# A change to a kernel

A Trainium2 kernel in raw Bass. Each change is traced through the code before it is run; then its result is given, and at the end why.

## The inputs

From the reference program:

~~~python
kernel_name = 'mk_decoder_postln_d2_seqx_r8_660d67'
~~~

The reference program's inputs, by name, type and shape:

~~~text
x: float32 [4, 256, 256]
ctx_512: float32 [4, 256, 64]
L0_attn_Wq: float32 [256, 256]
L0_attn_Wk: float32 [64, 256]
L0_attn_Wv: float32 [64, 256]
L0_attn_memory: float32 [64, 64]
L0_attn_memory_norm: float32 [64, 1]
L0_attn_memory_weight: float32 [1]
L0_xattn_Wq: float32 [64, 64]
L0_xattn_Wk: float32 [64, 64]
L0_xattn_gamma_raw: float32 []
L0_ffn_w_gate: float32 [256, 8]
L0_ffn_wi_0: float32 [8, 256, 128]
L0_ffn_wi_1: float32 [8, 256, 128]
L0_ffn_wo: float32 [8, 128, 256]
L1_attn_rms1_w: float32 [256]
L1_attn_rms2_w: float32 [256]
L1_attn_Wq: float32 [256, 1536]
L1_attn_Wk: float32 [256, 1536]
L1_attn_Wv: float32 [256, 3072]
L1_attn_Wa: float32 [256, 32]
L1_attn_Wb: float32 [256, 32]
L1_attn_Wg: float32 [256, 3072]
L1_attn_dt_bias: float32 [32]
L1_attn_A_log: float32 [32]
L1_attn_conv_q_w: float32 [1536, 4]
L1_attn_conv_k_w: float32 [1536, 4]
L1_attn_conv_v_w: float32 [3072, 4]
L1_attn_gnorm_w: float32 [96]
L1_attn_Wo: float32 [3072, 256]
L1_attn_W1: float32 [256, 704]
L1_attn_W3: float32 [256, 704]
L1_attn_W2: float32 [704, 256]
L1_xattn_Wq: float32 [256, 256]
L1_xattn_Wkv_expand: float32 [512, 64]
L1_xattn_Wout: float32 [256, 256]
L1_ffn_router_w: float32 [8, 256]
L1_ffn_shared_gate: float32 [176, 256]
L1_ffn_shared_up: float32 [176, 256]
L1_ffn_shared_down: float32 [256, 176]
L1_ffn_w_gate: float32 [8, 176, 256]
L1_ffn_w_up: float32 [8, 176, 256]
L1_ffn_w_down: float32 [8, 256, 176]
~~~

## The kernel

This version passes the check below. Parts that the changes do not touch are left out, as marked.

~~~python
import numpy as np
import concourse.bass as bass
from concourse import mybir
from contextlib import ExitStack
F32 = mybir.dt.float32
BF16 = mybir.dt.bfloat16
ALU = mybir.AluOpType
ACT = mybir.ActivationFunctionType
AX = mybir.AxisListType
P = 128
B, S, D = 4, 256, 256
N = B * S
NT = N // P
ST = S // P
DC = D // P
DCTX = 64
LN_EPS = 1e-5
class Steps:
    def __init__(self, eng, sem, passed):
        self.eng, self.sem, self.passed, self.base, self.k = eng, sem, passed, 0, 0
    def done(self, ins):
        ins.then_inc(self.sem, 1)
        self.k += 1
    def wait(self, alone=False):
        self.eng.wait_ge(self.sem, self.base + self.k)
        if alone:
            self.eng.sem_inc(self.passed, 1)
    def enter(self, i, per):
        self.before, self.per = self.base + self.k, per
        self.base, self.k = self.before + i * per, 0
    def leave(self, trips):
        assert self.k == self.per, (self.k, self.per)
        self.base, self.k = self.before + trips * self.per, 0
def build(nc, A, out, stages=6, start=0):
    ctx = ExitStack()
    with ctx:
        def sb(name, shape, dt=F32):
            return ctx.enter_context(nc.sbuf_tensor(name, shape, dt))
        def sem(name):
            return ctx.enter_context(nc.semaphore(name))
        ARENA = 26 * 1024
        arena = sb("arena", [P, ARENA])
        arena_at = [0]
        def wk(name, shape, dt=F32):
            n = int(np.prod(shape[1:]))
            words = -(-n // (2 if dt == BF16 else 1))
            words += words % 2
            ap = arena[0:shape[0], arena_at[0]:arena_at[0] + words]
            arena_at[0] += words
            assert arena_at[0] <= ARENA, (name, arena_at[0])
            ap = (ap.bitcast(BF16) if dt == BF16 else ap)[:, 0:n]
            dims = " ".join(f"d{i}" for i in range(1, len(shape)))
            return ap.rearrange(f"p ({dims}) -> p {dims}", **{f"d{i}": shape[i] for i in range(1, len(shape))})
        bank = [ctx.enter_context(nc.psum_tensor(f"bank{i}", [P, 512], F32)) for i in range(8)]
# ... lines 55 to 93 left out
        def rstd_act(act, layer):
            act.wait_ge(var_ready, layer)
            act.activation(rstd[:, :], rstd[:, :], ACT.Sqrt).then_inc(rstd_ready, 1)
        def transpose_x_pe(pe, layer):
            for half in range(2):
                for c in range(DC):
                    for j in range(4):
                        t = 4 * half + j
                        if c == 0:
                            pe.wait_ge(ln_done, NT * layer + t + 1)
                        ins = pe.transpose(bank[4 + 2 * c + half][:, j * P:(j + 1) * P],
                                           x_tok[:, t, c * P:(c + 1) * P], ident[:, :])
                    ins.then_inc(xT_blocks, 1)
        def store_xT_act(act, layer):
            n = 0
            for half in range(2):
                for c in range(DC):
                    n += 1
                    act.wait_ge(xT_blocks, 4 * layer + n)
                    act.activation(x_T[:, c, half * 512:(half + 1) * 512], bank[4 + 2 * c + half][:, :],
                                   ACT.Copy).then_inc(xT_ready, 1)
        arena_at[0] = 0
        NQ, NH, DH = 4, 8, 8
        DKV = NH * DH
        SCALE0 = float(1.0 / np.sqrt(np.float32(DH)))
        HC, GR = 3, 32
        QC = -(-NH // HC)
        QW = QC * P
        MW = DKV + 1
        a0_wq = wk("a0_wq", [P, DC, QW])
        a0_wk = wk("a0_wk", [P, DC, QW])
        a0_wv = wk("a0_wv", [P, DC, DKV])
        a0_mem = wk("a0_mem", [P, QC, NQ * MW])
        a0_w = sb("a0_w", [P, 4])
        a0_kscale = sb("a0_kscale", [P, HC])
        a0_kone = sb("a0_kone", [P, HC])
        a0_qtok = wk("a0_qtok", [P, NT, QW])
        a0_qA = wk("a0_qA", [P, QC, N])
        a0_km = wk("a0_km", [P, NH, N])
        a0_vx = wk("a0_vx", [P, NT, NH, GR])
        a0_elu = wk("a0_elu", [P, QC, N])
        neg_at = arena_at[0]
        a0_neg = wk("a0_neg", [P, QC, N])
        neg_end, arena_at[0] = arena_at[0], neg_at
        PB = 6
        a0_pT = wk("a0_pT", [P, PB, 2 * S])
        arena_at[0] = max(neg_end, arena_at[0])
        a0_qm = wk("a0_qm", [P, 2, S])
        a0_oT = wk("a0_oT", [P, S])
        a0_den = wk("a0_den", [P, NT, NQ])
        a0_ri = wk("a0_ri", [P, ST * NQ, HC])
        a0_o = wk("a0_o", [P, 2, ST * NQ, HC * DH])
        a0_loaded = sem("a0_loaded")
        a0_masks = sem("a0_masks")
        a0_vx_set = sem("a0_vx_set")
        a0_proj = sem("a0_proj")
        a0_act_stored = sem("a0_act_stored")
        a0_dve_stored = sem("a0_dve_stored")
        a0_exp = sem("a0_exp")
        a0_min = sem("a0_min")
        a0_elu_ready = sem("a0_elu_ready")
        a0_memdot = sem("a0_memdot")
        a0_mem_read = sem("a0_mem_read")
        a0_scores = sem("a0_scores")
        a0_max = sem("a0_max")
        a0_qm_blocks = sem("a0_qm_blocks")
        a0_qm_ready = sem("a0_qm_ready")
        a0_scores_T = sem("a0_scores_T")
        a0_probs = sem("a0_probs")
        a0_out = sem("a0_out")
        a0_oT_ready = sem("a0_oT_ready")
        a0_o_blocks = sem("a0_o_blocks")
        a0_o_read = sem("a0_o_read")
        a0_o_added = sem("a0_o_added")
        CHUNKS = [(b, c, min(HC, NH - HC * c)) for b in range(B) for c in range(QC)]
        UNITS = [(x, hl, g) for x, (b, c, nh) in enumerate(CHUNKS) for hl in range(nh) for g in range(NQ)]
        NU = len(UNITS)
        first_of = [min(u for u in range(NU) if UNITS[u][0] == x) for x in range(len(CHUNKS))]
        end_of = first_of[1:] + [NU]
        RU, LAG = 3, 6
        ROUNDS0 = -(-NU // RU) + LAG + 2
        def round_units(r):
            return [u for u in range(RU * r, RU * r + RU) if 0 <= u < NU]
        def chunks_ending(r):
            return [x for x in range(len(CHUNKS)) if end_of[x] - 1 in round_units(r)]
        def mem_tiles(r):
            return [t for t in (2 * r - 2, 2 * r - 1) if 0 <= t < NT]
        PROJ = {n: i + 1 for i, n in enumerate(
            "k00 k01 q0 q1 k10 k11 q2 q3 k20 k21 q4 q5 q6 q7 v qA0 qA1 qA2 qA3 qA4 qA5".split())}
        ACT_STORED = {n: i + 1 for i, n in enumerate(
            "q0 k10 k11 q2 k20 k21 q4 q6 qA0 qA1 qA2 qA3 qA4 qA5".split())}
        DVE_STORED = {n: i + 1 for i, n in enumerate("k00 k01 q1 q3 q5 q7 v".split())}
        def attn0_sync(sp):
            for dst, src in ((a0_wk[:, :, :], A["a0_wkP"].rearrange("(c p) a g h d -> p c (a g h d)", p=P)),
                             (a0_wq[:, :, :], A["a0_wqP"].rearrange("(c p) a g h d -> p c (a g h d)", p=P)),
                             (a0_wv[:, :, :], A["a0_wvT"].rearrange("(c p) n -> p c n", p=P)),
                             (a0_mem[:, :, :], A["a0_memP"].rearrange("g h d a k n -> (g h d) a (k n)")),
                             (a0_w[:, 0:1], A["a0_mw"].partition_broadcast(P))):
                sp.dma_start(dst, src).then_inc(a0_loaded, 16)
        def attn0_pe(pe):
            pe.wait_ge(a0_loaded, 16 * 5)
            def project_k(c):
                for half in range(2):
                    for i in range(DC):
                        ins = pe.matmul(bank[2 * c + half][:, :], a0_wk[:, i, c * P:(c + 1) * P],
                                        x_T[:, i, half * 512:(half + 1) * 512], start=(i == 0), stop=(i == DC - 1))
                    ins.then_inc(a0_proj, 1)
            def project_q(t):
                if t >= 2 and t % 2:
                    pe.wait_ge(a0_dve_stored, DVE_STORED[f"q{t - 2}"])
                elif t >= 2:
                    pe.wait_ge(a0_act_stored, ACT_STORED[f"q{t - 2}"])
                for i in range(DC):
                    ins = pe.matmul(bank[6 + t % 2][:, 0:QW], x_T[:, i, t * P:(t + 1) * P], a0_wq[:, i, :],
                                    start=(i == 0), stop=(i == DC - 1))
                ins.then_inc(a0_proj, 1)
            project_k(0)
            project_q(0)
            project_q(1)
            project_k(1)
            project_q(2)
            project_q(3)
            project_k(2)
            for t in range(4, NT):
                project_q(t)
            pe.wait_ge(a0_dve_stored, DVE_STORED["k00"])
            for t in range(NT):
                for i in range(DC):
                    ins = pe.matmul(bank[0][:, t * DKV:(t + 1) * DKV], x_T[:, i, t * P:(t + 1) * P], a0_wv[:, i, :],
                                    start=(i == 0), stop=(i == DC - 1))
            ins.then_inc(a0_proj, 1)
            for half in range(2):
                pe.wait_ge(a0_dve_stored, DVE_STORED["q7" if half else "q3"])
                pe.wait_ge(a0_act_stored, ACT_STORED["q6" if half else "q2"])
                for c in range(QC):
                    for j in range(4):
                        ins = pe.transpose(bank[1 + 3 * half + c][:, j * P:(j + 1) * P],
                                           a0_qtok[:, 4 * half + j, c * P:(c + 1) * P], ident[:, :])
                    ins.then_inc(a0_proj, 1)
            pe.wait_ge(a0_act_stored, ACT_STORED["qA5"])
            pe.wait_ge(a0_dve_stored, DVE_STORED["v"])
            def scores(u):
                x, hl, g = UNITS[u]
                b, c, nh = CHUNKS[x]
                r = slice(GR * g, GR * g + GR)
                if u >= RU:
                    pe.wait_ge(a0_max, u - RU + 1)
                for st in range(ST):
                    ins = pe.matmul(bank[u % RU][:, st * S:(st + 1) * S],
                                    a0_qA[r, c, b * S + st * P:b * S + (st + 1) * P],
                                    a0_km[r, HC * c + hl, b * S:(b + 1) * S], start=True, stop=True)
                ins.then_inc(a0_scores, 1)
            def memory_dots(t):
                if t == 0:
                    pe.wait_ge(a0_elu_ready, 1)
                if t >= 3:
                    pe.wait_ge(a0_mem_read, t - 2)
                for c in range(QC):
                    ins = pe.matmul(bank[3 + t % 3][:, 0:NQ * MW], a0_elu[:, c, t * P:(t + 1) * P], a0_mem[:, c, :],
                                    start=(c == 0), stop=(c == QC - 1))
                ins.then_inc(a0_memdot, 1)
            def max_rows(x, r):
                b, c, nh = CHUNKS[x]
                pe.wait_ge(a0_max, end_of[x])
                if x:
                    pe.wait_ge(a0_qm_ready, x)
                done = sum(len(chunks_ending(i - LAG - 2)) for i in range(r + 1))
                if done:
                    pe.wait_ge(a0_o_read, done)
                for st in range(ST):
                    ins = pe.transpose(bank[7][:, st * P:(st + 1) * P], a0_qtok[:, b * ST + st, c * P:(c + 1) * P],
                                       ident[:, :])
                ins.then_inc(a0_qm_blocks, 1)
            def scores_T(u):
                x, hl, g = UNITS[u]
                b, c, nh = CHUNKS[x]
                r = slice(GR * g, GR * g + GR)
                pe.wait_ge(a0_qm_ready, x + 1)
                if u >= RU:
                    pe.wait_ge(a0_probs, u - RU + 1)
                else:
                    pe.wait_ge(a0_mem_read, NT)
                for tc in range(ST):
                    ins = pe.matmul(bank[3 + u % RU][:, tc * S:(tc + 1) * S],
                                    a0_km[r, HC * c + hl, b * S + tc * P:b * S + (tc + 1) * P],
                                    a0_qm[r, x % 2, :], start=True, stop=True)
                ins.then_inc(a0_scores_T, 1)
            def values(u):
                x, hl, g = UNITS[u]
                b, c, nh = CHUNKS[x]
                pe.wait_ge(a0_probs, u + 1)
                if hl == 0 and g == 0 and x:
                    pe.wait_ge(a0_oT_ready, x)
                for tc in range(ST):
                    ins = pe.matmul(bank[6][GR * g:GR * g + GR, 0:S], a0_vx[:, b * ST + tc, HC * c + hl, :],
                                    a0_pT[:, u % PB, tc * S:(tc + 1) * S],
                                    start=(hl == 0 and tc == 0), stop=(hl == nh - 1 and tc == ST - 1))
                ins.then_inc(a0_out, 1)
            def outputs(x, r):
                pe.wait_ge(a0_oT_ready, x + 1)
                pe.wait_ge(a0_qm_ready, sum(len(chunks_ending(i - 1)) for i in range(r)))
                if x:
                    pe.wait_ge(a0_o_read, x)
                for st in range(ST):
                    ins = pe.transpose(bank[7][:, S + st * P:S + (st + 1) * P], a0_oT[:, st * P:(st + 1) * P],
                                       ident[:, :])
                ins.then_inc(a0_o_blocks, 1)
            for r in range(ROUNDS0):
                for u in round_units(r):
                    scores(u)
                for t in mem_tiles(r):
                    memory_dots(t)
                for x in chunks_ending(r - LAG - 2):
                    outputs(x, r)
                for u in round_units(r - LAG):
                    scores_T(u)
                for u in round_units(r - LAG - 1):
                    values(u)
                for x in chunks_ending(r - 1):
                    max_rows(x, r)
        def attn0_act(act):
            act.wait_ge(a0_loaded, 16 * 5)
            act.wait_ge(a0_masks, 1)
            act.activation(a0_w[:, 1:2], a0_w[:, 0:1], ACT.Exp, scale=-1.0).then_inc(a0_exp, 1)
            def store_q(t):
                act.wait_ge(a0_proj, PROJ[f"q{t}"])
                act.activation(a0_qtok[:, t, :], bank[6][:, 0:QW], ACT.Copy).then_inc(a0_act_stored, 1)
            def store_k(c, half):
                act.wait_ge(a0_proj, PROJ[f"k{c}{half}"])
                for hl in range(min(HC, NH - HC * c)):
                    ins = act.activation(a0_km[:, HC * c + hl, half * 512:(half + 1) * 512],
                                         bank[2 * c + half][:, :], ACT.Identity, bias=a0_kone[:, hl:hl + 1],
                                         scale=a0_kscale[:, hl:hl + 1])
                ins.then_inc(a0_act_stored, 1)
            store_q(0)
            store_k(1, 0)
            store_k(1, 1)
            store_q(2)
            store_k(2, 0)
            store_k(2, 1)
            store_q(4)
            store_q(6)
            for n in range(2 * QC):
                act.wait_ge(a0_proj, PROJ[f"qA{n}"])
                act.activation(a0_qA[:, n % QC, (n // QC) * 512:(n // QC + 1) * 512], bank[1 + n][:, :], ACT.Copy)\
                    .then_inc(a0_act_stored, 1)
            act.wait_ge(a0_min, 1)
            act.activation(a0_elu[:, :, :], a0_neg[:, :, :], ACT.Exp).then_inc(a0_exp, 1)
            def probs(u):
                act.wait_ge(a0_scores_T, u + 1)
                if u >= PB:
                    act.wait_ge(a0_out, u - PB + 1)
                act.activation(a0_pT[:, u % PB, :], bank[3 + u % RU][:, :], ACT.Exp).then_inc(a0_probs, 1)
            for r in range(ROUNDS0):
                for u in round_units(r - LAG):
                    probs(u)
                for x in chunks_ending(r - LAG - 1):
                    act.wait_ge(a0_out, end_of[x])
                    if x:
                        act.wait_ge(a0_o_blocks, x)
                    act.activation(a0_oT[:, :], bank[6][:, 0:S], ACT.Copy).then_inc(a0_oT_ready, 1)
                for x in chunks_ending(r - 1):
                    act.wait_ge(a0_qm_blocks, x + 1)
                    if x >= 2:
                        act.wait_ge(a0_scores_T, end_of[x - 2])
                    act.activation(a0_qm[:, x % 2, :], bank[7][:, 0:S], ACT.Copy).then_inc(a0_qm_ready, 1)
        def attn0_pool(pool):
            st = chains["pool"]
            st.done(pool.memset(a0_vx[:, :, :, :], 0.0))
            st.wait()
            for hl in range(HC):
                ins = pool.memset(a0_vx[:, :, hl::HC, hl * MH + DH], 1.0)
            ins.then_inc(a0_vx_set, 1)
            pool.wait_ge(a0_mem_read, NT)
            st.done(pool.tensor_tensor(res[:, :, :], res[:, :, :], x_tok[:, :, :], ALU.add))
            st.wait()
            for x, (b, c, nh) in enumerate(CHUNKS):
                pool.wait_ge(a0_o_read, x + 1)
                for a in range(ST):
                    out_t = res[:, b * ST + a, :].rearrange("p (g n) -> p g n", g=NQ)\
                        [:, :, c * HC * DH:(c * HC + nh) * DH]
                    ins = pool.tensor_tensor(out_t, out_t, a0_o[:, x % 2, a * NQ:(a + 1) * NQ, 0:nh * DH], ALU.add)
                ins.then_inc(a0_o_added, 1)
        MH = DH + 1
        def attn0_dve(dve):
            st = chains["dve"]
            dve.wait_ge(a0_masks, 1)
            dve.wait_ge(a0_exp, 1)
            st.done(dve.tensor_scalar(a0_w[:, 2:3], a0_w[:, 1:2], 1.0, None, ALU.add))
            st.wait()
            st.done(dve.reciprocal(a0_w[:, 2:3], a0_w[:, 2:3]))
            st.wait()
            st.done(dve.tensor_scalar(a0_w[:, 3:4], a0_w[:, 2:3], -1.0, 1.0, ALU.mult, ALU.add))
            for half in range(2):
                dve.wait_ge(a0_proj, PROJ[f"k0{half}"])
                for hl in range(HC):
                    ins = dve.tensor_scalar(a0_km[:, hl, half * 512:(half + 1) * 512], bank[half][:, :],
                                            a0_kscale[:, hl:hl + 1], a0_kone[:, hl:hl + 1], ALU.mult, ALU.add)
                ins.then_inc(a0_dve_stored, 1)
            for t in range(1, NT, 2):
                dve.wait_ge(a0_proj, PROJ[f"q{t}"])
                dve.tensor_copy(a0_qtok[:, t, :], bank[7][:, 0:QW]).then_inc(a0_dve_stored, 1)
            st.wait()
            dve.wait_ge(a0_vx_set, 1)
            dve.wait_ge(a0_proj, PROJ["v"])
            for hl in range(HC):
                ins = dve.tensor_scalar(a0_vx[:, :, hl::HC, hl * MH:hl * MH + DH],
                                        bank[0][:, :].rearrange("p (t h d) -> p t h d", t=NT, h=NH)[:, :, hl::HC, :],
                                        a0_w[:, 3:4], None, ALU.mult)
            ins.then_inc(a0_dve_stored, 1)
            dve.wait_ge(a0_act_stored, ACT_STORED["qA5"])
            dve.tensor_scalar(a0_neg[:, :, :], a0_qA[:, :, :], 0.0, None, ALU.min).then_inc(a0_min, 1)
            def row_max(u):
                x, hl, g = UNITS[u]
                b, c, nh = CHUNKS[x]
                dve.wait_ge(a0_scores, u + 1)
                dve.tensor_reduce(a0_qtok[:, b * ST:(b + 1) * ST, c * P + g * GR + HC * DH + hl],
                                  bank[u % RU][:, :].rearrange("p (a n) -> p a n", a=ST), AX.X, ALU.max,
                                  negate=True).then_inc(a0_max, 1)
            def elu():
                dve.wait_ge(a0_exp, 2)
                st.done(dve.tensor_scalar(a0_neg[:, :, :], a0_qA[:, :, :], 0.0, -1.0, ALU.max, ALU.add))
                st.wait()
                dve.tensor_tensor(a0_elu[:, :, :], a0_elu[:, :, :], a0_neg[:, :, :], ALU.add).then_inc(a0_elu_ready, 1)
            def memory_part(t):
                dots = bank[3 + t % 3][:, 0:NQ * MW].rearrange("p (g n) -> p g n", g=NQ)
                dve.wait_ge(a0_memdot, t + 1)
                st.done(dve.reciprocal(a0_den[:, t, :], dots[:, :, DKV]))
                st.wait()
                st.done(dve.tensor_scalar(a0_den[:, t, :], a0_den[:, t, :], a0_w[:, 2:3], None, ALU.mult))
                st.wait()
                dve.tensor_tensor(res[:, t, :].rearrange("p (g n) -> p g n", n=DKV), dots[:, :, 0:DKV],
                                  a0_den[:, t, :].unsqueeze(2).to_broadcast([P, NQ, DKV]), ALU.mult)\
                    .then_inc(a0_mem_read, 1)
            def norm(x):
                b, c, nh = CHUNKS[x]
                o = bank[7][:, S:2 * S].rearrange("p (a n) -> p a n", n=GR)[:, :, 0:nh * MH]\
                    .rearrange("p a (h d) -> p a h d", d=MH)
                dve.wait_ge(a0_o_blocks, x + 1)
                st.done(dve.reciprocal(a0_ri[:, :, 0:nh], o[:, :, :, DH]))
                st.wait()
                if x >= 2:
                    dve.wait_ge(a0_o_added, x - 1)
                dve.tensor_tensor(a0_o[:, x % 2, :, 0:nh * DH].rearrange("p a (h d) -> p a h d", d=DH),
                                  o[:, :, :, 0:DH], a0_ri[:, :, 0:nh].unsqueeze(3).to_broadcast([P, ST * NQ, nh, DH]),
                                  ALU.mult).then_inc(a0_o_read, 1)
            for r in range(ROUNDS0):
                for u in round_units(r):
                    row_max(u)
                if r == 0:
                    elu()
                for t in mem_tiles(r):
                    memory_part(t)
                for x in chunks_ending(r - LAG - 2):
                    norm(x)
            dve.wait_ge(a0_o_added, len(CHUNKS))
        arena_at[0] = 0
        TOPK = int(S * 0.3)
        ROUNDS = -(-TOPK // 8)
        X1_HEADS, X1_DH = 4, DCTX // 4
        X1_SCALE = 1.0 / (float(np.sqrt(np.float32(X1_DH))) * X1_HEADS)
        x1_w = sb("x1_w", [DCTX, 2, 2 * DCTX])
        x1_g = sb("x1_g", [P, 4])
        x1_qk = wk("x1_qk", [DCTX, 2 * S])
        x1_sim = wk("x1_sim", [P, ST, S])
        x1_sig = wk("x1_sig", [P, ST, S])
        x1_work = wk("x1_work", [P, ST, S])
        x1_top = wk("x1_top", [P, ST, 8])
        x1_A = wk("x1_A", [P, ST, S])
        x1_sum = wk("x1_sum", [P, ST, S])
        x1_loaded = sem("x1_loaded")
        x1_proj = sem("x1_proj")
        x1_qk_ready = sem("x1_qk_ready")
        x1_scores = sem("x1_scores")
        x1_sim_ready = sem("x1_sim_ready")
        x1_A_ready = sem("x1_A_ready")
        x1_AT = sem("x1_AT")
        x1_done = sem("x1_done")
        x1_gamma = sem("x1_gamma")
        def xattn0_sync(sp):
            for j in range(2):
                sp.dma_start(x1_w[:, j, j * DCTX:(j + 1) * DCTX], A["x1_wqT"]).then_inc(x1_loaded, 16)
                sp.dma_start(x1_w[:, j, (1 - j) * DCTX:(2 - j) * DCTX], A["x1_wkT"]).then_inc(x1_loaded, 16)
            sp.dma_start(x1_g[:, 0:1], A["x1_gamma"].partition_broadcast(P)).then_inc(x1_loaded, 16)
        def xattn0_pe(pe):
            pe.wait_ge(x1_loaded, 80)
            with pe.Fori(0, B) as b:
                pe.wait_ge(x1_qk_ready, b + 1)
                for j in range(2):
                    ins = pe.matmul(bank[0][:, j * S:(j + 1) * S], x1_w[:, j, :], ctx_T[:, bass.ds(b * S, S)],
                                    start=True, stop=True)
                ins.then_inc(x1_proj, 1)
                pe.wait_ge(x1_qk_ready, b + 2)
                pe.wait_ge(x1_sim_ready, b + 1)
                for st in range(ST):
                    ins = pe.matmul(bank[1][:, st * S:(st + 1) * S], x1_qk[:, st * P:(st + 1) * P], x1_qk[:, S:],
                                    start=True, stop=True)
                ins.then_inc(x1_scores, 1)
                pe.wait_ge(x1_A_ready, b + 1)
                pe.wait_ge(x1_done, b + 1)
                for mt in range(ST):
                    for st in range(ST):
                        ins = pe.transpose(bank[2][:, mt * S + st * P:mt * S + (st + 1) * P],
                                           x1_A[:, st, mt * P:(mt + 1) * P], ident[:, :])
                ins.then_inc(x1_AT, 1)
        def xattn0_act(act):
            act.wait_ge(x1_loaded, 80)
            act.activation(x1_g[:, 1:2], x1_g[:, 0:1], ACT.Sigmoid).then_inc(x1_gamma, 1)
            act.sem_inc(x1_qk_ready, 1)
            act.sem_inc(x1_sim_ready, 1)
            with act.Fori(0, B) as b:
                act.wait_ge(x1_proj, b + 1)
                act.activation(x1_qk[:, :], bank[0][0:DCTX, :], ACT.Copy).then_inc(x1_qk_ready, 1)
                act.wait_ge(x1_done, b + 1)
                act.wait_ge(x1_scores, b + 1)
                act.activation(x1_sim[:, :, :].rearrange("p a n -> p (a n)"), bank[1][:, :], ACT.Copy, scale=X1_SCALE)
                act.activation(x1_sig[:, :, :].rearrange("p a n -> p (a n)"), bank[1][:, :], ACT.Sigmoid,
                               scale=X1_SCALE).then_inc(x1_sim_ready, 1)
# ... lines 512 to 552 left out
        E, DFF = 8, 128
# ... lines 554 to 600 left out
        def exp_logits_act(act, time):
            act.wait_ge(rt_shifted, time)
            act.activation(rt_exp[:, :, :], rt_exp[:, :, :], ACT.Exp).then_inc(rt_exp_ready, 1)
# ... lines 604 to 619 left out
        def moe0_sync(sp):
            sp.dma_start(m2_gate[:, :, :], A["m2_gate"].rearrange("(c p) n -> p c n", p=P)).then_inc(m2_loaded, 16)
        def moe0_stream(sp):
            with sp.Fori(0, E // 2) as e2:
                for i in range(2):
                    e = e2 * 2 + i
                    sp.wait_ge(m2_down, e * 4 + 4)
                    for dst, name in ((m2_wi[0][i], "m2_wi0"), (m2_wi[1][i], "m2_wi1")):
                        sp.dma_start(dst[:, :, :].unsqueeze(1),
                                     A[name].rearrange("e (c p) n -> p e c n", p=P)[:, bass.ds(e, 1), :, :])\
                            .then_inc(m2_w[i], 16)
                    sp.dma_start(m2_wo[i][:, :].unsqueeze(1),
                                 A["m2_wo"].rearrange("e p n -> p e n")[:, bass.ds(e, 1), :]).then_inc(m2_w[i], 16)
# ... lines 633 to 644 left out
                    def up(half):
                        pe.wait_ge(m2_hidden, e * 2 + half + 1)
                        for j in range(2):
                            for c in range(DC):
                                ins = pe.matmul(bank[2 * half + j][:, :], m2_wi[j][i][:, c, :],
                                                x_T[:, c, half * 512:(half + 1) * 512],
                                                start=(c == 0), stop=(c == DC - 1))
                        ins.then_inc(m2_up, 1)
                    def down(half):
                        pe.wait_ge(m2_hidden, e * 2 + half + 3)
                        for pair in range(2):
                            pe.wait_ge(m2_added, e * 4 + half * 2 + pair + 1)
                            for j in range(2):
                                ins = pe.matmul(bank[4 + 2 * half + pair][:, j * D:(j + 1) * D],
                                                m2_hid[half][:, (2 * pair + j) * P:(2 * pair + j + 1) * P],
                                                m2_wo[i][:, :], start=True, stop=True)
                            ins.then_inc(m2_down, 1)
# ... lines 662 to 666 left out
        def moe0_act(act):
            exp_logits_act(act, 1)
            with act.Fori(0, E) as e:
                for half in range(2):
                    act.wait_ge(m2_hidden, e * 2 + half + 1)
                    act.wait_ge(m2_up, e * 2 + half + 1)
                    act.activation(m2_act[half][:, :], bank[2 * half][:, :], ACT.Silu).then_inc(m2_silu, 1)
# ... lines 674 to 701 left out
        H, DK, DV = 32, 48, 96
        HG = 4
        NG = H // HG
        KP = 64
        GV = HG * DV
        VC = GV // P
        PAD = 3
        CS = 4
        U = ST * HG
        BLK = 32
        FF, FC = 704, 8
        FP = FF // FC
# ... lines 714 to 753 left out
        PT = wk("PT", [P, ST, HG, P])
# ... lines 755 to 765 left out
        R = wk("R", [P, ST, HG, DV])
# ... lines 767 to 775 left out
        X = wk("X", [P, ST, HG, DV])
# ... lines 777 to 797 left out
        LOOP_SEMS = {
# ... lines 799 to 806 left out
        AHEAD = LOOP_SEMS["dve_front"].split()
# ... lines 808 to 812 left out
        def before(name, it):
            n, per = nth[name]
            return it * per + n
        def after(name, it):
            n, per = nth[name]
            return it * per + n + (per if name in AHEAD else 0)
# ... lines 819 to 834 left out
        def rms_dve(dve, time, src):
            st = chains["dve"]
            dve.wait_ge(rms_sum, NT * (time + 1))
            dve.tensor_scalar(g3_ms[:, :], g3_ms[:, :], 1.0 / D, 1e-5, ALU.mult, ALU.add).then_inc(rms_ms, 1)
            dve.wait_ge(rms_root, time + 1)
            st.done(dve.reciprocal(g3_ms[:, :], g3_ms[:, :]))
            st.wait()
            for t in range(NT):
                dve.tensor_scalar(h_tok[:, t, :], src[:, (t + 4 * time) % NT, :], g3_ms[:, t:t + 1], None, ALU.mult).then_inc(rms_tok, 1)
        def rms_pe(pe, time):
            for half in range(2):
                for c in range(DC):
                    for j in range(4):
                        t = 4 * half + j
                        if c == 0:
                            pe.wait_ge(rms_tok, NT * time + t + 1)
                        ins = pe.transpose(bank[4 + 2 * c + half][:, j * P:(j + 1) * P],
                                           h_tok[:, t, c * P:(c + 1) * P], ident[:, :])
                    ins.then_inc(rms_blocks, 1)
            pe.wait_ge(rms_T, 4 * (time + 1))
# ... lines 855 to 872 left out
            def load_group(hg):
                for dst, name in ((g3_wk, "g3_wk"), (g3_wq, "g3_wq")):
                    src = A[name].rearrange("(c p) (h d) -> p c h d", p=P, d=DK)
                    for c in range(DC):
                        sp.dma_start(dst[:, c, :, 0:DK], src[:, c, bass.ds(hg * HG, HG), :]).then_inc(g3_w, 16)
                for dst, name in ((g3_wv, "g3_wv"), (g3_wg, "g3_wg")):
                    sp.dma_start(dst[:, :, :], A[name].rearrange("(c p) n -> p c n", p=P)[:, :, bass.ds(hg * GV, GV)])\
                        .then_inc(g3_w, 16)
            def load_wo(hg):
                sp.dma_start(g3_wo[:, :, :].unsqueeze(1),
                             A["g3_wo"].rearrange("(g c p) n -> p g c n", p=P, c=VC)[:, bass.ds(hg, 1), :, :])\
                    .then_inc(g3_wo_arrived, 16)
# ... lines 885 to 902 left out
        LEVELS = (2, 4, 8, 16)
        def odd_cols(ap, s):
            return ap.rearrange("p u (b two s) -> p u b two s", two=2, s=s)[:, :, :, 1, :]
# ... lines 906 to 921 left out
                def ready(name, alone=False):
                    pe.wait_ge(L[name], after(name, it))
                    if alone:
                        pe.sem_inc(pe_passed, 1)
                def project(name, w, dst):
                    for m in range(2):
                        for c in range(DC):
                            ins = pe.matmul(dst[:, m * S:(m + 1) * S],
                                            w[:, c, 2 * m:2 * m + 2, :].rearrange("p h d -> p (h d)"),
                                            h_T[:, c, bass.ds(b * S, S)],
                                            start=(c == 0), stop=(c == DC - 1))
                    ins.then_inc(L[name], 1)
                def project_v(parts):
                    for m in parts:
                        for c in range(DC):
                            ins = pe.matmul(bank[6 + m // 2][:, (m % 2) * S:(m % 2 + 1) * S],
                                            g3_wv[:, c, m * P:(m + 1) * P], h_T[:, c, bass.ds(b * S, S)],
                                            start=(c == 0), stop=(c == DC - 1))
                    if m == VC - 1:
                        ins.then_inc(L["proj_v"], 1)
                def gate(st):
                    for c in range(DC):
                        ins = pe.matmul(bank[4 + st][:, 0:GV], hb[:, c, st * P:(st + 1) * P], g3_wg[:, c, :],
                                        start=(c == 0), stop=(c == DC - 1))
                    if st:
                        ins.then_inc(L["gate"], 1)
# ... lines 948 to 960 left out
                def level_z(n):
                    pe.wait_ge(L["lev_ym"], it * 4 + n + 1)
                    pe.sem_inc(pe_passed, 1)
                    for u in range(U):
                        for q in range(4):
                            r = slice(BLK * q, BLK * q + BLK)
                            ins = pe.matmul(bank[1][r, u * 16:(u + 1) * 16], T_c[r, u, :], Yc[r, u, :],
                                            start=True, stop=True)
                    ins.then_inc(L["lev_z"], 1)
                def transpose_P(st):
                    for h in range(HG):
                        ins = pe.transpose(bank[2 + st][:, h * P:(h + 1) * P], Pm[:, st, h, :], ident[:, :])
                    if st:
                        ins.then_inc(L["PTb"], 1)
                def tok_v(st):
                    for m in range(VC):
                        ins = pe.transpose(bank[6 + st][:, m * P:(m + 1) * P], vS[:, m, st * P:(st + 1) * P], ident[:, :])
                    ins.then_inc(L["tok_v" if st else "tok_v0"], 1)
                def products(name, dst, src, st):
                    for h in range(HG):
                        ins = pe.matmul(bank[dst + st][:, h * P:(h + 1) * P], src[:, h // 2, st * P:(st + 1) * P],
                                        kM[:, h, st * P:(st + 1) * P], start=True, stop=True)
                    ins.then_inc(L[name if st else name + "0"], 1)
                def exponents():
                    ready("gM")
                    ready("x_v")
                    for st in range(ST):
                        ins = pe.matmul(bank[6 + st][:, :], upto[:, :], gM[:, st, :, :].rearrange("p h n -> p (h n)"),
                                        start=True, stop=True)
                    ins.then_inc(L["L"], 1)
                def tok_kq(st):
                    for i, src in enumerate((kS, qS)):
                        for m in range(2):
                            ins = pe.transpose(bank[4 + st][:, (2 * i + m) * P:(2 * i + m + 1) * P],
                                               src[:, m, st * P:(st + 1) * P], ident[:, :])
                    ins.then_inc(L["tok_kq" if st else "tok_kq0"], 1)
                def outputs(st):
                    for m in range(VC):
                        ins = pe.matmul(bank[3][:, st * D:(st + 1) * D], oT[:, st, m, :], g3_wo[:, m, :],
                                        start=(m == 0), stop=(m == VC - 1))
                    if st:
                        ins.then_inc(L["out"], 1)
                def outputs_T():
                    if back:
                        ready("PT")
                    ready("og")
                    for st in range(ST):
                        for m in range(VC):
                            ins = pe.transpose(bank[2 + st][:, m * P:(m + 1) * P], og[:, st, m * P:(m + 1) * P],
                                               ident[:, :])
                    ins.then_inc(L["oTb"], 1)
# ... lines 1012 to 1173 left out
        def load_exp_ln(act):
            act.add_instruction(mybir.InstLoadActFuncSet(
                name=nc.get_next_instruction_name(), engine=mybir.EngineType.Activation, act_func_set_id=6, ins=[], outs=[]))
# ... lines 1177 to 1191 left out
                def ready(name):
                    act.wait_ge(L[name], after(name, it))
                def project(name, src, x, y, m0, n):
                    ready("proj_" + name)
                    for m in range(n):
                        p = bank[src + m // 2][:, (m % 2) * S:(m % 2 + 1) * S]
                        act.activation(x[:, m, PAD:], p, ACT.Copy)
                        ins = act.activation(y[:, m, :], p, ACT.Copy, scale=cwb[:, m0 + m, CS - 1:CS])
                    ins.then_inc(L["x_" + name], 1)
# ... lines 1201 to 1311 left out
                def ready(name):
                    pool.wait_ge(L[name], after(name, it))
                    pool.sem_inc(pool_passed, 1)
# ... lines 1315 to 1407 left out
                def ready(name):
                    dve.wait_ge(L[name], after(name, it))
                def conv_tap(name, x, y, m0, n, tap):
                    if tap == 0:
                        ready("x_" + name)
                    else:
                        st_.wait()
                    for m in range(n):
                        ins = dve.scalar_tensor_tensor(y[:, m, :], x[:, m, tap:tap + S], cwb[:, m0 + m, tap:tap + 1],
                                                       y[:, m, :], ALU.mult, ALU.add)
                    if tap == CS - 2:
                        ins.then_inc(L["y_" + name], 1)
                    else:
                        st_.done(ins)
                def mask_y(n):
                    dve.wait_ge(L["lev_y"], it * 4 + n + 1)
                    dve.tensor_tensor(Yc[:, :, :], bank[0][:, 0:U * 16].rearrange("p (u n) -> p u n", u=U),
                                      y_mask[:, n, :].unsqueeze(1).to_broadcast([P, U, 16]), ALU.mult)\
                        .then_inc(L["lev_ym"], 1)
                def subtract_z(n):
                    s = LEVELS[n]
                    dve.wait_ge(L["lev_z"], it * 4 + n + 1)
                    st_.done(dve.tensor_tensor(odd_cols(TT_c, s), odd_cols(TT_c, s),
                                               bank[1][:, 0:U * 16].rearrange("p (u b s) -> p u b s", u=U, s=s),
                                               ALU.subtract))
                    st_.wait()
                    dve.transpose(T_c[:, :, :].rearrange("p u n -> p (u n)"),
                                  TT_c[:, :, :].rearrange("p u n -> p (u n)")).then_inc(L["lev_t"], 1)
# ... lines 1436 to 1582 left out
        PER = 24
# ... lines 1584 to 1615 left out
        XH, XD = 16, D // 16
        VW = 32
        XG = 4
        SCALE4 = float(1.0 / np.sqrt(np.float32(XD)))
        PW = S + P
# ... lines 1621 to 1660 left out
        def xattn1_sync(sp):
            for dst, src in ((x4_wq[:, :, :], A["x4_wqT"].rearrange("(c p) n -> p c n", p=P)),
                             (x4_wk[:, :], A["x4_wkvT"][:, 0:D]), (x4_wv[:, :], A["x4_wkvT"][:, D:]),
                             (x4_wo[:, :, :], A["x4_woT"].rearrange("(c p) n -> p c n", p=P))):
                sp.dma_start(dst, src).then_inc(x4_loaded, 16)
        def xattn1_pe(pe):
# ... lines 1667 to 1690 left out
            def blocks(b, ns, last=False):
                def scores(n):
                    if n % 8 == 0:
                        pe.wait_ge(x4_qv, b * DC + n // 8 + 1)
                    pe.wait_ge(x4_keys, b * XH + n + 1)
                    pe.wait_ge(x4_probs, b * XH + n + 1)
                    s_bank, q, k = bank[n % 2], x4_qb[n // 8 % DC], x4_km[n % 2]
                    pe.matmul(s_bank[:, 0:P], q[:, 0:P], k[:, 0:P], start=True, stop=False)
                    pe.matmul(s_bank[:, 0:P], ident_bf[:, :], causal_bf[:, :], start=False, stop=True)
                    pe.matmul(s_bank[:, P:PW], q[:, P:S], k[:, :], start=True, stop=False)
                    pe.matmul(s_bank[:, S:PW], ident_bf[:, :], causal_bf[:, :], start=False, stop=True)\
                        .then_inc(x4_scores, 1)
                def transposes(n):
                    pe.wait_ge(x4_probs, b * XH + n + 3)
                    pe.wait_ge(x4_pT_ready, b * XH + n + 1)
                    for dst, src in ((0, 0), (P, P), (S, S)):
                        ins = pe.transpose(bank[2 + n % 2][:, dst:dst + P], x4_p[n % 2][:, src:src + P], ident[:, :])
                    ins.then_inc(x4_pT_blocks, 1)
                def values(n):
                    h, g = n // XG, n % XG
                    if g == 0:
                        pe.wait_ge(x4_oT_ready, b * 4 + h + 1)
                    pe.wait_ge(x4_pT_ready, b * XH + n + 3)
                    o, v = bank[4 + h % 2][g * VW:(g + 1) * VW, :], x4_vb[n // 8 % DC]
                    pe.matmul(o[:, 0:S], v[:, 0, n % 8, :], x4_pT[n % 2][:, 0:S], start=True, stop=False)
                    pe.matmul(o[:, P:S], v[:, 1, n % 8, :], x4_pT[n % 2][:, S:PW], start=False, stop=True)\
                        .then_inc(x4_out, 1)
                def outputs(h):
                    pe.wait_ge(x4_oT_ready, b * 4 + h + 3)
                    pe.wait_ge(x4_o_read, b * 4 + h + 1)
                    for st in range(ST):
                        ins = pe.transpose(bank[6 + h % 2][:, st * P:(st + 1) * P],
                                           x4_oT[h % 2][:, st * P:(st + 1) * P], ident[:, :])
                    ins.then_inc(x4_o_blocks, 1)
                for n in ns:
                    if not (last and n >= XH):
                        scores(n)
                    if n >= 1 and not (last and n > XH):
                        transposes(n - 1)
                    if n >= 2 and not (last and n > XH + 1):
                        values(n - 2)
                    if n >= 7 and n % XG == 3:
                        outputs(n // XG - 1)
# ... lines 1734 to 1761 left out
                def outputs(h):
                    act.wait_ge(x4_o_blocks, b * 4 + h + 1)
                    act.wait_ge(x4_out, (b * 4 + h + 1) * XG + XH)
                    act.activation(x4_oT[h % 2][:, :], bank[4 + h % 2][:, 0:S], ACT.Copy).then_inc(x4_oT_ready, 1)
# ... lines 1766 to 1814 left out
                def norm(h):
                    o = bank[6 + h % 2][:, 0:ST * P].rearrange("p (a g d) -> p a g d", a=ST, g=XG)
                    dve.wait_ge(x4_o_blocks, b * 4 + h + 3)
                    st.done(dve.reciprocal(x4_ri[h % 2][:, :, :], o[:, :, :, XD]))
                    st.wait()
                    dve.tensor_tensor(x4_o[:, bass.ds(b * ST, ST), h * XG:(h + 1) * XG, :], o[:, :, :, 0:XD],
                                      x4_ri[h % 2][:, :, :].unsqueeze(3).to_broadcast([P, ST, XG, XD]), ALU.mult)\
                        .then_inc(x4_o_read, 1)
# ... lines 1823 to 1849 left out
        IW = 176
        IC = 2
        IP = IW // IC
# ... lines 1853 to 1890 left out
        def moe1_sync(sp):
            for dst, src in ((m5_router[:, :, :], A["m5_routerT"].rearrange("(c p) n -> p c n", p=P)),
                             (m5_sh[:, 0, :, :], A["m5_sgT"].rearrange("(c p) n -> p c n", p=P)),
                             (m5_sh[:, 1, :, :], A["m5_suT"].rearrange("(c p) n -> p c n", p=P)),
                             (m5_shd[:, :, :], A["m5_sdT"].rearrange("(c p) n -> p c n", p=IP))):
                sp.dma_start(dst, src).then_inc(m5_loaded, 16)
        def moe1_stream(sp):
            with sp.Fori(0, E // 2) as e2:
                for i in range(2):
                    e = e2 * 2 + i
                    sp.wait_ge(m5_cast, e + 1)
                    for j, name in enumerate(("m5_wgT", "m5_wuT")):
                        sp.dma_start(m5_stage[i][:, j, :, :].unsqueeze(1),
                                     A[name].rearrange("e (c p) n -> p e c n", p=P)[:, bass.ds(e, 1), :, :])\
                            .then_inc(m5_arrived[i], 16)
                    sp.dma_start(m5_staged[i][:, :, :].unsqueeze(1),
                                 A["m5_wdT"].rearrange("e (c p) n -> p e c n", p=IP)[:, bass.ds(e, 1), :, :])\
                        .then_inc(m5_arrived[i], 16)
        def moe1_cast_pool(pool):
            pool.sem_inc(m5_cast, 2)
            with pool.Fori(0, E // 2) as e2:
                for i in range(2):
                    e = e2 * 2 + i
                    pool.wait_ge(m5_arrived[i], (e2 + 1) * 48)
                    pool.sem_inc(pool_passed, 1)
                    pool.tensor_copy(m5_gu[:, bass.ds(e, 1), :].rearrange("p a n -> p (a n)"),
                                     m5_stage[i][:, :, :, :].rearrange("p j c n -> p (j c n)"))
                    pool.tensor_copy(m5_dn[:, bass.ds(e, 1), :].rearrange("p a n -> p (a n)"),
                                     m5_staged[i][:, :, :].rearrange("p c n -> p (c n)")).then_inc(m5_cast, 1)
# ... lines 1920 to 2035 left out
        def moe1_pool(pool):
            pool.wait_ge(m5_s_added, 4)
            pool.sem_inc(m5_acc, 4)
            with pool.Fori(0, E) as e:
                for q in range(4):
                    pool.wait_ge(m5_acc, e * 4 + q + 1)
                    pool.wait_ge(m5_mul, e * 4 + q + 5)
                    pool.tensor_tensor(res[:, 2 * q:2 * q + 2, :], res[:, 2 * q:2 * q + 2, :], m5_prod[q][:, :, :],
                                       ALU.add).then_inc(m5_acc, 1)
# ... lines 2045 to 2085 left out
        LAYERS = [
# ... lines 2087 to 2095 left out
        def _(sp):
            sp.dma_start(x_tok[:, :, :], A["x"].rearrange("b (h p) d -> p (b h) d", p=P)).then_inc(x_loaded, 16)
            sp.dma_start(ctx_T[:, :], A["ctx_T"]).then_inc(x_loaded, 16)
            for layer in LAYERS:
                layer[0](sp)
            moe1_stream(sp)
            for layer in LAYERS:
                layer[1](sp)
            sp.wait_ge(ln_done, NT * (len(LAYERS) + 1))
            sp.dma_start(out.rearrange("b (h p) d -> p (b h) d", p=P), x_tok[:, :, :]).then_inc(out_sent, 16)
            sp.wait_ge(out_sent, 16)
        @block.gpsimd
        def _(pool):
            chains["pool"] = Steps(pool, pool_steps, pool_passed)
            constants_pool(pool)
            constants4_pool(pool)
            constants3_pool(pool)
            for n, layer in enumerate(LAYERS):
                if n == min(1, len(LAYERS) - 1) and stages > 1:
                    moe1_cast_pool(pool)
                layer[5](pool)
        @block.scalar
        def _(act):
            for n, layer in enumerate(LAYERS):
                store_xT_act(act, n)
                act.wait_ge(xT_ready, 4 * (n + 1))
                layer[3](act)
                rstd_act(act, n + 1)
        @block.vector
        def _(dve):
            chains["dve"] = Steps(dve, dve_steps, dve_passed)
            dve.wait_ge(x_loaded, 32)
            dve.sem_inc(ln_done, NT)
            for n, layer in enumerate(LAYERS):
                layer[4](dve)
                layer_norm_dve(dve, n + 1)
        @block.tensor
        def _(pe):
            pe.wait_ge(consts_ready, 1)
            for n, layer in enumerate(LAYERS):
                transpose_x_pe(pe, n)
                pe.wait_ge(xT_ready, 4 * (n + 1))
                layer[2](pe)
# ... lines 2139 to 2168 left out
def kernel(**inputs):
    import concourse.bacc as _bacc
    from concourse.bass_utils import run_bass_kernel_spmd as _run
    nc = _bacc.Bacc("TRN2", target_bir_lowering=False, num_devices=1)
    arrays = layouts(inputs)
    aps = {k: nc.dram_tensor(f"in_{k}", v.shape, mybir.dt.from_np(v.dtype), kind="ExternalInput").ap()
           for k, v in arrays.items()}
    out = nc.dram_tensor("out", (B, S, D), F32, kind="ExternalOutput").ap()
    build(nc, aps, out)
    r = _run(nc, [{f"in_{k}": v for k, v in arrays.items()}], core_ids=[0])
    return r.results[0]["out"]
~~~

## The check

Each version is built for the chip and then run in the instruction-level simulator with its race detector on. The run must end, and the outputs must be finite and agree with the reference within bounds. A version can fail by a data race, a semaphore race, a deadlock, NaN or inf, wrong values, a read of memory that it has not written, or a refusal by the build. The simulator fills memory that was never written with NaN and refuses most reads of bytes that still belong to an earlier tile. The race detector takes semaphore waits and drains, with what follows from them, as order. Queue order serves between TensorE's matmuls and transposes, except in the row-tile case below; on another engine it does not order a compute instruction's write after an earlier compute instruction's read, whatever the distance. It also counts as data races, when nothing orders them, two engines on one PSUM bank and 32-partition quadrant, reads included; two matmuls from different row tiles of one tiling mode into one bank and quadrant; and two Pool instructions in which different Q7 cores both read or both write the same 16 partitions, the cores being counted from each operand's start partition. A wait on an engine's compute instruction covers its earlier compute instructions. Most reads of SBUF or PSUM bytes last written under another tensor's name are refused, padding included.

## Change 1, to the kernel above

~~~diff
--- before.py
+++ after.py
@@ -299,16 +299,17 @@
                                        ident[:, :])
                 ins.then_inc(a0_o_blocks, 1)
             for r in range(ROUNDS0):
-                for u in round_units(r):
-                    scores(u)
                 for t in mem_tiles(r):
                     memory_dots(t)
                 for x in chunks_ending(r - LAG - 2):
                     outputs(x, r)
-                for u in round_units(r - LAG):
-                    scores_T(u)
-                for u in round_units(r - LAG - 1):
-                    values(u)
+                for i in range(RU):
+                    for u in round_units(r)[i:i + 1]:
+                        scores(u)
+                    for u in round_units(r - LAG)[i:i + 1]:
+                        scores_T(u)
+                    for u in round_units(r - LAG - 1)[i:i + 1]:
+                        values(u)
                 for x in chunks_ending(r - 1):
                     max_rows(x, r)
         def attn0_act(act):
~~~

### Trace

1. The diff is one hunk, in the PE round loop of `attn0_pe`.
 a. `scores(u)` for `round_units(r)` moves from the head of the round to after `memory_dots` and `outputs`. Banks 0 to 2; semaphores `a0_max`, `a0_scores`.
 b. `scores_T` (banks 3 to 5; `a0_qm_ready`, `a0_probs`, `a0_mem_read`, `a0_scores_T`) and `values` (bank 6; `a0_probs`, `a0_oT_ready`, `a0_out`) are no longer three and three. For i = 0, 1, 2 the order is scores i, scores_T i, values i.
 c. `max_rows` stays last. No operand, shape, count or wait value changes. ACT, DVE and Pool programs are untouched.

2. Numbers. `NH = 8`, `HC = 3` gives `QC = 3`, with nh of 3, 3, 2. Times `NQ = 4` that is 12, 12, 8 units per batch, so NU = 128. first_of = 0, 12, 24, 32, 44, 56, 64, 76, 88, 96, 108, 120. `RU = 3`, `LAG = 6`, ROUNDS0 = 43 + 8 = 51. Slices of `round_units` for negative rounds are empty. Round 42 holds only 126 and 127, and its slice [2:3] is empty. Every unit is still issued exactly once and in ascending order, so the counts hold.

3. Can `memory_dots` ahead of `scores` stall? Round 1 issues t = 0, 1, and t = 0 waits `a0_elu_ready` 1. DVE signals that in its round 0 after row_max(0..2), whose scores were issued in PE round 0. For t = 5 in round 3, `a0_mem_read` must reach 3, which is memory_part(2) in DVE round 2. That needs only scores of rounds 0 to 2. At t = 7 in round 4 the wait is for 5, memory_part(4) of DVE round 3. No same-round dependence exists, so this closes.

4. Can `outputs(x, r)` ahead of `scores` stall? It waits `a0_oT_ready` x + 1. ACT copies that chunk in its round r - 1, after probs of round r - 1, fed by PE round r - 1. It waits `a0_qm_ready` for max_rows issued through round r - 1, and `a0_o_read` x from norm(x - 1). Chunks end at least two rounds apart, so that norm sits in an earlier DVE round. Example: chunk 0 ends in round 3, so outputs(0) runs at r = 11 and norm(0) in DVE round 11 after row_max(33..35). The norm then waits for scores issued later on PE, but outputs(0) does not wait for norm(0). Closed.

5. Do the moved matmuls share a bank across row tiles? scores and scores_T use 32-row tiles selected by g, but write banks 0 to 2 and 3 to 5 respectively. Within a bank, unit u follows u - 3 behind `a0_max` or `a0_probs`, each signalled by a reader that had waited for unit u - 3. `values` contracts over 128 partitions into bank 6, quadrant g. Memory dots end in round 4, while scores_T begins in round 6 behind `a0_mem_read` NT. No bank conflict comes from the new mix. The waits stay inside the helpers, so operand readiness travels with them.

6. Does any accumulation get broken by interleaving? In `values`, `start` is given at hl = 0, tc = 0 for each quadrant g of bank 6. The Trainium skill's PSUM page says the clearing reaches the bank in the written quadrants only. No scores or scores_T instruction writes bank 6, so the inserted work between hl steps does not disturb it.

7. `scores_T` waits. For u = 3i and up, `a0_probs` u - 2 is a unit of the previous PE round. `a0_qm_ready` x + 1: chunk 3 (32..43) ends in round 14, max_rows(3) at 15, scores_T(32) at 16. Previous rounds supply both.

8. `values` waits. `a0_probs` u + 1 concerns a unit whose scores_T was issued one round earlier. The second wait is `if hl == 0 and g == 0 and x: pe.wait_ge(a0_oT_ready, x)`. On ACT, each round first runs `for u in round_units(r - LAG): probs(u)` for all three units, then `for x in chunks_ending(r - LAG - 1)` waits `a0_out` and copies bank 6 with `.then_inc(a0_oT_ready, 1)`. So the question is whether values(first_of[x]) can stand in the same round as the end of chunk x - 1, before all scores_T of that round.

9. Aligned case, chunk 1: first unit 12 is in group 4, PE round 11, index 0. Chunk 0 ended in group 3, and its copy is in ACT round 10, after probs(12..14), all fed by PE round 10. values(12) proceeds.

10. Chunk 3: first unit 32 is index 2 of group 10, PE round 17. Chunk 2 ends at 31 in the same group, so its copy is in ACT round 17 after probs(33), (34), (35). In the new order scores_T(33), scores_T(34) and scores_T(35) are all ahead of values(32), and values(31) is ahead too. It passes. Units 44 and 56 also have index 2 and behave alike.

11. Chunk 6: first unit 64 = 3·21 + 1 is index 1 of group 21, PE round 28. Chunk 5 is [56, 64) and ends at 63 in the same group. PE round 28 now runs: scores(84), scores_T(66), values(63), scores(85), scores_T(67), values(64), scores(86), scores_T(68), values(65). values(64) waits `a0_oT_ready` >= 6.

12. Who supplies the sixth increment? It is the copy for x = 5 in ACT round 28. Before it in ACT's stream stands probs(68), with `act.wait_ge(a0_scores_T, u + 1)` = 69. scores_T(68) makes that increment, and on PE it comes after values(64). At that point `a0_scores_T` is 68 and `a0_oT_ready` is 5. ACT cannot pass its wait, and PE cannot pass its own. No other line increments either semaphore. In the old order scores_T(66..68) all preceded values(63), so ACT reached the copy. The circle is closed on every schedule.

13. Could a race be reported before round 28? scores(84) and scores(85) precede the stall behind `a0_max` 82 and 83, from DVE round 27. `a0_pT` slot reuse is held by `a0_out`, `a0_oT` reuse by `a0_o_blocks`, and the `a0_qm` slot by `a0_scores_T`. Bank 7 is held by `a0_qm_ready` and `a0_o_read`. None depended on the old placement.

14. Weighing: builds, operands and data ordering look intact through round 27. The two-engine cycle at values(64) against probs(68) is certain and comes first. The forecast is a hang in batch 1 to 2 of the first attention layer.

Verdict before the run: it deadlocks (chance of passing: 2 in 100).

### Result

The version deadlocked.

~~~text
DeadlockException: Deadlock detected!
simulate(): machine quiescent with 38 timeline(s) still parked — deadlock:
  core 0 I-1067: parked on SemWait { wait: SyncWait { sync_type: semaphore, id: 127, ant_name: Some("a0_scores_T"), wait_mode: sem_ge_imm, wait_value: Some(69), wait_reg: None }, receive_overhead_ns: 4 }
  core 0 I-2285: parked on SemWait { wait: SyncWait { sync_type: semaphore, id: 123, ant_name: Some("a0_scores"), wait_mode: sem_ge_imm, wait_value: Some(87), wait_reg: None }, receive_overhead_ns: 7 }
  core 0 I-365: parked on SemWait { wait: SyncWait { sync_type: semaphore, id: 132, ant_name: Some("a0_o_read"), wait_mode: sem_ge_imm, wait_value: Some(6), wait_reg: None }, receive_overhead_ns: 35 }
[cut]
~~~

## Trying a fix

Step 12 found it: `a0_scores_T` 69 is ACT's probs(68). `a0_scores` 87 is DVE's row_max(86) and `a0_o_read` 6 Pool's x = 5, both downstream; PE's `a0_oT_ready` 6 is cut. Copying before `probs` also covers first units 76 and 88, index 1 too.

~~~diff
--- before.py
+++ after.py
@@ -347,6 +347,4 @@
                 act.activation(a0_pT[:, u % PB, :], bank[3 + u % RU][:, :], ACT.Exp).then_inc(a0_probs, 1)
             for r in range(ROUNDS0):
-                for u in round_units(r - LAG):
-                    probs(u)
                 for x in chunks_ending(r - LAG - 1):
                     act.wait_ge(a0_out, end_of[x])
@@ -354,4 +352,6 @@
                         act.wait_ge(a0_o_blocks, x)
                     act.activation(a0_oT[:, :], bank[6][:, 0:S], ACT.Copy).then_inc(a0_oT_ready, 1)
+                for u in round_units(r - LAG):
+                    probs(u)
                 for x in chunks_ending(r - 1):
                     act.wait_ge(a0_qm_blocks, x + 1)
~~~

The copy for x = 5 needs `a0_out` 64 from values(63), whose probs ran in ACT round 27, and `a0_o_blocks` 5 from an earlier round. PE needs only probs of earlier rounds to reach values(63), so the new early wait closes no other circle. Counts, operands and slot guards are unchanged. The remaining risk is a hidden ordering that used the copy after `probs`; none is seen in the printed waits. Chance of passing: 93 in 100.

The patched version passed the check.

The pass confirms that putting ACT's bank 6 copy before the round's `probs` cures the deadlock in the simulator with the PE interleaving kept whole; the patched version was not run on a chip. It gives up an overlap: in a round with a copy, all of the round's `probs` now wait for `a0_out` of the ending chunk, so where that chunk ends at index 2 they can no longer run ahead of its last `values`.

## Why change 1 failed

Two in-order queues deadlock when each waits for an increment placed behind the other's wait; the rule comes from the code. Before the change, all three `scores_T` of a PE round stood ahead of its first `values`, which let ACT finish three `probs` and reach the copy. A chip would hang too: the Trainium skill's page on debugging hangs names an unsatisfiable set of semaphore waits as a cause. The chip case is not run.

The trace in hindsight. The forecast was right, and steps 11 and 12 decided it: they predict `a0_scores_T` stuck at 68, one short of the printed wait. Recounted, the first units 32, 44 and 56 have index 2 in their groups, and 64 is the first with index 1, so round 28 is the first place that can close the cycle. The first run bears out steps 3, 4 and 13 as far as round 28. The patched version keeps the changed PE order and passes, which bears out steps 3 to 6 to the end of the loop. In step 12, "No other line increments either semaphore" also speaks for left-out lines; the parked wait for `a0_scores_T` 69 agrees with it.

To carry over. When grouped calls on one engine are interleaved call by call, check each wait for an increment that another engine makes only after consuming the whole group, and test first units at every index within a group, not only the aligned ones.
